# A change to a kernel

A Trainium2 kernel in raw Bass. Each change is traced through the code before it is run; then its result is given, and at the end why.

## The inputs

The reference program's inputs, by name, type and shape:

~~~text
x: float32 [50000, 64]
src: int32 [50000]
dst: int32 [50000]
edge_attr_64: float32 [50000, 64]
edge_type_64: int32 [50000]
L0_gnn_W: float32 [128, 256]
L0_gnn_att: float32 [1, 4, 128]
L0_gnn_bias: float32 [64]
L0_gnn_bn_gamma: float32 [4]
L0_gnn_bn_beta: float32 [4]
L2_gnn_rel_embed: float32 [64, 64]
L2_gnn_W: float32 [64, 64]
L3_gnn_W: float32 [64, 64]
L3_gnn_b: float32 [64]
L3_gnn_Wr: float32 [64, 64]
L3_gnn_br: float32 [64]
~~~

## The kernel

This version passes the check below. Parts that the changes do not touch are left out, as marked.

~~~python
import concourse.bass as bass
from concourse import mybir
from contextlib import ExitStack
P = 128
D = 64
N = 50000
TILES = 392
NPAD = TILES * P
K = 4
CHUNK = K * P
CHUNKS = TILES // K
LAST_REAL = N - (CHUNKS - 1) * CHUNK
NS = {"first": 5, "l0": 5, "l2": 6}
OS = 6
GS = 4
LAG = 2
ROWS = 8
NCHUNKS = TILES // ROWS
SORT_N = 1 << 16
SORT_F = SORT_N // P
HEADS = 4
SPLIT = 32384
NEG_TOP = 0xFFFF - 0x80
POS_OFF = SPLIT - 0x80
BIG = 1e30
CLAMP = 30.0
LOG_TOP = 40.0
LN_EPS = 1e-5
SEGS = 32
SEG_LEN = NPAD // SEGS
STEPS = 2 * TILES
# ... lines 32 to 37 stand in the diff
fp32 = mybir.dt.float32
bf16 = mybir.dt.bfloat16
i32 = mybir.dt.int32
u32 = mybir.dt.uint32
ALU = mybir.AluOpType
ACT = mybir.ActivationFunctionType
AX = mybir.AxisListType.X
def gnn_kernel(nc, x, rec, src, dst, ident, w0, att, bias0, gamma, beta, samehead,
               rel, w2, w3, b3, br3, out):
    ctx = ExitStack()
    def dram(name, shape, dt=fp32):
        return nc.dram_tensor(name, shape, dt, kind="Internal").ap()
    h0 = dram("h0", (NPAD, D))
    h1 = dram("h1", (NPAD, D))
    h2 = dram("h2", (NPAD, D))
    x1 = dram("x1", (NPAD, D))
    x2 = dram("x2", (NPAD, D))
    x3 = dram("x3", (NPAD, D))
    g0 = dram("g0", (NPAD, D))
    rec2 = dram("rec2", (NPAD, 2 * D + 2), i32)
    y2 = dram("y2", (NPAD, D))
    hop0 = dram("hop0", (NPAD, D))
    same_src = dram("same_src", (SORT_N,))
    sp_j = dram("sp_j", (CHUNKS, P, K * HEADS * D))
    logits = dram("logits", (HEADS, NPAD))
    shares = dram("shares", (HEADS, NPAD))
    types_row = dram("types_row", (TILES, P))
    with ctx:
        def sb_in(c, name, shape, dt=fp32):
            return c.enter_context(nc.sbuf_tensor("sb_" + name, shape, dt))
        def ps_in(c, name, shape):
            return c.enter_context(nc.psum_tensor("ps_" + name, shape, fp32))
        def sem_in(c, name):
            return nc.alloc_semaphore(name=name)
        def sb(name, shape, dt=fp32):
            return sb_in(ctx, name, shape, dt)
        def sem(name):
            return ctx.enter_context(nc.semaphore(name))
        by_src = sb("by_src", [P, SORT_F, 3], i32)
        by_dst = sb("by_dst", [P, SORT_F], i32)
        type_of = sb("type_of", [P, TILES])
        inv_cnt = sb("inv_cnt", [P, TILES])
        inv_root = sb("inv_root", [P, TILES])
# ... lines 81 to 86 stand in the diff
        minus_half = sb("minus_half", [P, ROWS])
        ready = sem("ready")
        node_stack = ExitStack()
        node = [sb_in(node_stack, f"node{a}", [P, SORT_F + 2]) for a in range(2)]
        def await_in_loop(eng, semaphore, value):
            eng.wait_ge(semaphore, value)
            eng.sem_inc(ready, 1)
        def fresh(m, slots):
            return isinstance(m, int) and m < slots
        def pipeline(eng, count, parts, slots=2, peel_last=False):
            most = max(lag for _, lag in parts)
            low = (most + 2 * slots - 1) // slots * slots
            high = (count - 1 if peel_last else count) // slots * slots
            def straight(n):
                for f, lag in parts:
                    m = n - lag
                    if 0 <= m < count:
                        f(m, m % slots, m // slots, m < slots)
            for n in range(low):
                straight(n)
            with eng.Fori(low // slots, high // slots) as i:
                for r in range(slots):
                    for f, lag in parts:
                        s = (r - lag) % slots
                        f(i * slots + (r - lag), s, i + (r - lag - s) // slots, False)
            for n in range(high, count + most):
                straight(n)
        def times(s, slots):
            return (CHUNKS - s + slots - 1) // slots
# ... lines 116 to 135 left out
        def node_pass(kind, x_in, x_new, h_new):
# ... lines 137 to 139 left out
            with ExitStack() as c:
# ... lines 141 to 328 left out
                if kind == "l2":
                    @block.tensor
                    def _(pe):
                        pe.wait_ge(consts, 64)
                        def turn(m, s, h, first):
# ... lines 334 to 336 left out
                            for j in range(ROWS // 2):
                                ins = nc.tensor.transpose(ps_yt[:, j * P:(j + 1) * P],
                                                          mi[s][:, 2 * j:2 * j + 2, :].rearrange("p k f -> p (k f)"), eye[:, :])
# ... lines 340 to 348 left out
                        def turn_h(m, s, h, first):
# ... lines 350 to 352 left out
                            for j in range(ROWS // 2):
                                ins = nc.tensor.transpose(ps_ht[:, j * P:(j + 1) * P],
                                                          hn[s][:, 2 * j:2 * j + 2, :].rearrange("p k f -> p (k f)"), eye[:, :])
                            ins.then_inc(fs["ht"], 1)
                        def last(m, s, h, first):
# ... lines 358 to 365 left out
                        pipeline(pe, NCHUNKS, [(turn, 0), (last, 6), (project, 0), (turn_h, 5)], ns)
# ... lines 367 to 377 left out
        far = sb_in(front_stack, "far", [P, TILES], i32)
        far_parts = [sb_in(front_stack, f"far_part{n}", [P, TILES], i32) for n in range(3)]
# ... lines 380 to 386 left out
        def hold(sp, lo, hi):
            for n in range(lo, hi):
                if n < CHUNKS:
                    if n >= FS:
                        sp.wait_ge(held_out[n % FS], 16 * (n // FS))
                    sp.dma_start(held[n % FS].bitcast(i32)[:, :, :], edges_of(rec, n)).then_inc(held_in[n % FS], 16)
                m = n - 3
                if 0 <= m < CHUNKS:
                    sp.wait_ge(held_got[m % FS], 16 * K * (m // FS + 1))
                    sp.dma_start(edges_of(rec2, m), held[m % FS].bitcast(i32)[:, :, :]).then_inc(held_out[m % FS], 16)
# ... lines 397 to 402 left out
        with ExitStack() as c:
            c.enter_context(nc.cleanup_on_exit())
            raw = [sb_in(c, "raw_src", [P, SORT_F], i32), sb_in(c, "raw_dst", [P, SORT_F], i32)]
            slot = sb_in(c, "slot", [P, SORT_F], i32)
            pidi = sb_in(c, "pidi", [P, 1], i32)
            signs_i = sb_in(c, "signs_i", [P, 8], i32)
            signs_t = sb_in(c, "signs_t", [P, 8], i32)
            signs = sb_in(c, "signs", [P, 8])
            key = [[sb_in(c, f"key{a}{b}", [P, SORT_F]) for b in range(2)] for a in range(2)]
            below = [sb_in(c, f"below{a}", [P, SORT_F]) for a in range(2)]
            work = [sb_in(c, f"work{a}", [P, SORT_F]) for a in range(2)]
            high = [sb_in(c, f"high{a}", [P, SORT_F], i32) for a in range(2)]
            same = sb_in(c, "same", [P, SORT_F])
            row_key = sb_in(c, "row_key", [P, SORT_F])
            high_part = [sb_in(c, f"high_part{a}", [P, SORT_F], i32) for a in range(2)]
            low_part = [sb_in(c, f"low_part{a}", [P, SORT_F], i32) for a in range(2)]
            top_part = [sb_in(c, f"top_part{a}", [P, SORT_F], i32) for a in range(2)]
            number = sb_in(c, "number", [P, SORT_F], i32)
# ... lines 421 to 439 left out
            def _(sp):
                sp.dma_start(raw[0][:, :], src.rearrange("(p f) -> p f", p=P)).then_inc(loaded, 16)
                sp.dma_start(raw[1][:, :], dst.rearrange("(p f) -> p f", p=P)).then_inc(loaded, 16)
                sp.dma_start(eye[:, :], ident).then_inc(loaded, 16)
# ... lines 444 to 452 left out
            def _(dve):
                v = nc.vector
                done = [0, 0]
                def link(a, ins):
                    done[a] += 1
                    ins.then_inc(chain[a], 1)
                def after(a):
                    if done[a]:
                        dve.wait_ge(chain[a], done[a])
                dve.wait_ge(far_in, 16)
                v.tensor_scalar(far_parts[0][:, :], far[:, :], 7, 7, ALU.logical_shift_right, ALU.bitwise_and).then_inc(far_made, 1)
# ... lines 464 to 471 left out
                v.tensor_scalar(signs_t[:, 0:1], pidi[:, :], 1, None, ALU.logical_shift_right).then_inc(signed, 1)
# ... lines 473 to 476 left out
                for m in range(1, 8):
                    v.tensor_scalar(signs_i[:, m:m + 1], signs_t[:, 1:2], m - 1, 1, ALU.logical_shift_right,
# ... lines 479 to 484 left out
                for a in range(2):
                    link(a, v.tensor_scalar(below[a][:, :], raw[a][:, :], float(SPLIT), None, ALU.is_lt))
                    link(a, v.tensor_scalar(work[a][:, :], raw[a][:, :], -2.0, float(NEG_TOP + POS_OFF), ALU.mult, ALU.add))
                for a in range(2):
                    after(a)
                    link(a, v.tensor_tensor(work[a][:, :], work[a][:, :], below[a][:, :], ALU.mult))
                for a in range(2):
                    after(a)
                    link(a, v.scalar_tensor_tensor(high[a][:, :], raw[a][:, :], float(-POS_OFF), work[a][:, :],
# ... lines 494 to 497 left out
                for a in range(2):
                    after(a)
                    link(a, v.tensor_tensor(key[a][0].bitcast(i32)[:, :], high[a][:, :], payload[a][:, :], ALU.bitwise_or))
# ... lines 501 to 509 left out
                def stage(a, bit, last):
# ... lines 511 to 513 left out
                    for side, op in ((0, ALU.min), (1, ALU.max)):
                        ins = v.tensor_tensor(tv[:, :, side, :], sv[:, :, 0, :], sv[:, :, 1, :], op)
                        if last:
# ... lines 517 to 560 left out
                for a in range(2):
                    after(a)
                    bits = key[a][at[a]].bitcast(i32)
                    link(a, v.tensor_scalar(high[a][:, :], bits[:, :], 16, None, ALU.logical_shift_right))
                    link(a, v.tensor_scalar(raw[a][:, :], bits[:, :], 0xFFFF, None, ALU.bitwise_and))
                    link(a, v.memset(node[a][:, :], -1.0))
                for a in range(2):
                    after(a)
                    link(a, v.tensor_scalar(below[a][:, :], high[a][:, :], 32768.0, None, ALU.is_ge))
                    link(a, v.tensor_scalar(work[a][:, :], high[a][:, :], -2.0, float(NEG_TOP - POS_OFF), ALU.mult, ALU.add))
                for a in range(2):
                    after(a)
                    link(a, v.tensor_tensor(work[a][:, :], work[a][:, :], below[a][:, :], ALU.mult))
                for a in range(2):
                    after(a)
                    v.scalar_tensor_tensor(node[a][:, 1:SORT_F + 1], high[a][:, :], float(POS_OFF), work[a][:, :],
                                           ALU.add, ALU.add).then_inc(decoded[a], 1)
                def rows(a, to, of):
                    link(a, v.tensor_scalar(high_part[a][:, :], of, 7, 7, ALU.logical_shift_right, ALU.bitwise_and))
                    link(a, v.tensor_scalar(low_part[a][:, :], of, 127, 3, ALU.bitwise_and, ALU.logical_shift_left))
                    after(a)
                    link(a, v.tensor_tensor(high_part[a][:, :], high_part[a][:, :], low_part[a][:, :], ALU.bitwise_or))
                    link(a, v.tensor_scalar(top_part[a][:, :], of, 0x1FC00, None, ALU.bitwise_and))
# ... lines 584 to 600 left out
            def _(pe):
# ... lines 602 to 607 left out
                for k in range(FIRST_CROSS, 17):
                    for half in range(2):
                        n = 2 * (k - FIRST_CROSS) + half
                        for a in range(2):
# ... lines 612 to 615 left out
                            for j in range(4):
                                piece = s[:, j * P:(j + 1) * P] if half == 0 else \
                                    s.rearrange("p (q j) -> p j q", j=4)[:, j, :]
                                ins = nc.tensor.transpose(turned[a][:, j, :], piece, eye[:, :])
# ... lines 620 to 622 left out
                for n, (a, source, _, made) in enumerate(FINALS):
                    pe.wait_ge(decoded[a], made)
                    for j in range(4):
                        ins = nc.tensor.transpose(final[n][:, j, :], source[:, j * P:(j + 1) * P], eye[:, :])
# ... lines 627 to 631 left out
                    at = [(b + k) % 2 for b in at]
                at = [(b + 2) % 2 for b in at]
                for k in range(FIRST_CROSS, 17):
                    for half in range(2):
                        n = 2 * (k - FIRST_CROSS) + half
                        for a in range(2):
                            act.wait_ge(back[a], n + 1)
                            o = key[a][at[a]][:, :]
                            o = o.rearrange("p (q j) -> p j q", j=4) if half == 0 else \
                                o.rearrange("p (j q) -> p j q", j=4)
                            nc.scalar.copy(o, turned[a][:, :, :]).then_inc(moved[a], 1)
                            at[a] = 1 - at[a]
                            at[a] = (at[a] + (k - 7 if half == 0 else 7 + 1)) % 2
                act.wait_ge(decoded[0], 1)
                act.dma_start(node[0][1:P, 0:1], node[0][0:P - 1, SORT_F:SORT_F + 1]).then_inc(shifted, 16)
                act.wait_ge(decoded[0], 2)
                act.dma_start(same_src.rearrange("(p f) -> p f", p=P), same[:, :]).then_inc(flags_out, 16)
                for n, (_, _, target, _) in enumerate(FINALS):
                    act.wait_ge(final_t, n + 1)
                    nc.scalar.copy(target.rearrange("p (q j) -> p j q", j=4), final[n][:, :, :]).then_inc(final_c, 1)
                act.wait_ge(flags_out, 16)
        with ExitStack() as c:
            c.enter_context(nc.cleanup_on_exit())
            HALF = STEPS // 2
            step_i = sb_in(c, "step_i", [P, STEPS], i32)
            step_no = sb_in(c, "step_no", [P, STEPS])
            lane_i = sb_in(c, "lane_i", [P, P], i32)
            tile_i = sb_in(c, "tile_i", [P, 4], i32)
            tile_no = sb_in(c, "tile_no", [P, 4])
# ... lines 661 to 666 stand in the diff
            picked = [[sb_in(c, f"picked{a}{j}", [P, STEPS]) for j in range(4)] for a in range(2)]
            below_end = [sb_in(c, f"below_end{a}", [P, STEPS]) for a in range(2)]
            ends = [sb_in(c, f"ends{a}", [P, 1]) for a in range(2)]
            all_ones = sb_in(c, "all_ones", [P, P])
            ei = [sb_in(c, f"ei{a}", [1, STEPS], i32) for a in range(2)]
            ni = [sb_in(c, f"ni{a}", [1, STEPS], i32) for a in range(2)]
            slot_i = [sb_in(c, f"slot_i{a}", [1, STEPS], i32) for a in range(2)]
            part_i = [sb_in(c, f"part_i{a}", [1, GROUPS // 2], i32) for a in range(2)]
            full_i = [sb_in(c, f"full_i{a}", [1, GROUPS // 2], i32) for a in range(2)]
            ps_tile = [ps_in(c, f"p_tile{a}", [P, 2, 512]) for a in range(2)]
            ps_key = [ps_in(c, f"p_key{a}", [P, 2, 512]) for a in range(2)]
            p_made = sem_in(c, "p_made")
            p_dve = [sem_in(c, f"p_dve{a}") for a in range(2)]
            p_past = [sem_in(c, f"p_past{a}") for a in range(2)]
            p_tile = [sem_in(c, f"p_tile{a}") for a in range(2)]
            p_picked = [sem_in(c, f"p_picked{a}") for a in range(2)]
            p_key = [sem_in(c, f"p_key{a}") for a in range(2)]
            p_taken = [sem_in(c, f"p_taken{a}") for a in range(2)]
            p_ends = [sem_in(c, f"p_ends{a}") for a in range(2)]
            p_turned = [sem_in(c, f"p_turned{a}") for a in range(2)]
            block = c.enter_context(nc.Block())
            v = nc.vector
            @block.gpsimd
            def _(pool):
                for a in range(2):
                    pool.memset(step_table[a][:, :], 0).then_inc(p_made, 1)
                pool.iota(tile_i[:, :], pattern=[[1, 4]], base=0, channel_multiplier=4).then_inc(p_made, 1)
                pool.iota(step_i[:, :], pattern=[[1, STEPS]], base=0, channel_multiplier=0).then_inc(p_made, 1)
                pool.iota(lane_i[:, :], pattern=[[1, P]], base=0, channel_multiplier=0).then_inc(p_made, 1)
                pool.memset(all_ones[:, :], 1.0).then_inc(p_made, 1)
                fetch(pool, FRONT, CHUNKS)
            @block.sync
            def _(sp):
                hold(sp, FRONT, CHUNKS + 3)
# ... lines 701 to 703 left out
            def _(dve):
                done = [0, 0]
                def link(a, ins):
                    done[a] += 1
                    ins.then_inc(p_dve[a], 1)
                def after(a):
                    dve.wait_ge(p_dve[a], done[a])
# ... lines 711 to 714 left out
                for a in sides:
                    after(a)
                    link(a, v.tensor_scalar(last_i[a][:, :], last_i[a][:, :], 7, None, ALU.logical_shift_right))
# ... lines 718 to 720 left out
                link(0, v.tensor_scalar(bound[:, :], pid[:, :], float(ROWS), None, ALU.mult))
                v.tensor_copy(lane[:, :], lane_i[:, :])
                for a in sides:
                    after(a)
                    link(a, v.tensor_copy(last[a][:, :], last_i[a][:, :]))
                for a in sides:
                    after(0)
                    after(a)
                    link(a, v.tensor_tensor(last[a][:, :], last[a][:, :], tile_no[:, :], ALU.add))
                for a in sides:
                    after(a)
                    link(a, v.tensor_scalar(past[a][:, :], step_no[:, :], last[a][:, 0:1], None, ALU.is_gt))
                for j in range(1, 4):
                    for a in sides:
                        after(a)
                        ins = v.scalar_tensor_tensor(past[a][:, :], step_no[:, :], last[a][:, j:j + 1], past[a][:, :], ALU.is_gt, ALU.add)
# ... lines 737 to 740 left out
                for a in sides:
                    dve.wait_ge(p_tile[a], 1)
                    tiles_now = ps_tile[a][:, :, 0:HALF]
# ... lines 744 to 748 left out
                    dve.sem_inc(p_taken[a], 1)
                for a in sides:
                    link(a, v.tensor_tensor(node_tile[a][:, :], step_no[:, :], edge_tile[a][:, :], ALU.subtract))
                for a in sides:
                    after(a)
                    link(a, v.tensor_scalar(below_end[a][:, :], node_tile[a][:, :], bound[:, 0:1], None, ALU.is_lt))
                    link(a, v.tensor_scalar(ei[a][:, :], edge_tile[a][0:1, :], float(TILES - 1), None, ALU.min))
                    link(a, v.tensor_copy(ni[a][:, :], node_tile[a][0:1, :]))
                for a in sides:
                    after(a)
                    v.tensor_reduce(ends[a][:, :], below_end[a][:, :], AX, ALU.add).then_inc(p_ends[a], 1)
                def of_group(t):
                    return t[:, :].rearrange("o (g k) -> o g k", k=8)[:, ::-1, ::-1]
                tables = [step_table[a][:, :].rearrange("o (g r) -> o g r", r=REGS) for a in sides]
                for a in sides:
                    link(a, v.tensor_scalar(tables[a][:, :, 0:8], of_group(ei[a]), float(WIDE), None, ALU.mult))
                    link(a, v.tensor_scalar(slot_i[a][:, :], ni[a][:, :], RING - 1, None, ALU.bitwise_and))
                    link(a, v.tensor_copy(part_i[a][:, :], of_group(ei[a])[:, :, 7]))
                    link(a, v.tensor_scalar(full_i[a][:, :], of_group(ni[a])[:, :, 7], 3, None, ALU.logical_shift_right))
                for a in sides:
                    after(a)
                    link(a, v.tensor_scalar(tables[a][:, :, 12:20], of_group(slot_i[a]), float(P), None, ALU.mult))
                    link(a, v.tensor_scalar(tables[a][:, :, 8], part_i[a][:, :], -1.0, float(TILES), ALU.mult, ALU.add))
                    link(a, v.tensor_scalar(tables[a][:, :, 9], full_i[a][:, :], -1.0, float(NCHUNKS), ALU.mult, ALU.add))
                for a in sides:
                    dve.wait_ge(p_key[a], 1)
                    for h in range(2):
                        link(a, v.scalar_tensor_tensor(near_key[a][:, (1 - h) * HALF:(2 - h) * HALF][:, ::-1],
                                                       node_tile[a][:, h * HALF:(h + 1) * HALF], float(P), ps_key[a][:, h, 0:HALF],
                                                       ALU.mult, ALU.subtract))
# ... lines 779 to 784 stand in the diff
            def _(pe):
                pe.wait_ge(p_made, 6)
                for a in range(2):
                    pe.wait_ge(p_past[a], 1)
                    for h in range(2):
                        ins = nc.tensor.matmul(ps_tile[a][:, h, 0:HALF], all_ones[:, :], past[a][:, h * HALF:(h + 1) * HALF],
                                               start=True, stop=True)
                    ins.then_inc(p_tile[a], 1)
                for a in range(2):
                    for j in range(4):
                        pe.wait_ge(p_picked[a], j + 1)
                        for h in range(2):
                            ins = nc.tensor.matmul(ps_key[a][:, h, 0:HALF], node[a][:, 1 + j * P:1 + (j + 1) * P],
                                                   picked[a][j][:, h * HALF:(h + 1) * HALF], start=(j == 0), stop=(j == 3))
                    ins.then_inc(p_key[a], 1)
# ... lines 800 to 805 stand in the diff
        with ExitStack() as c:
            c.enter_context(nc.cleanup_on_exit())
            cat = [sb_in(c, f"cat{s}", [P, K, 3 * D + 2]) for s in range(GS)]
            ends_row = [sb_in(c, f"ends_row{s}", [P, 4, K], i32) for s in range(GS)]
            xsrc = sb_in(c, "xsrc", [P, CHUNK])
            xdst = [sb_in(c, f"xdst{s}", [P, CHUNK]) for s in range(GS)]
            expd = [sb_in(c, f"expd{q}", [P, K, HEADS * D]) for q in range(2)]
            logd = [sb_in(c, f"logd{q}", [P, K, HEADS * D]) for q in range(2)]
            soft = [sb_in(c, f"soft{s}", [P, K, HEADS * D]) for s in range(GS)]
            both = [sb_in(c, f"both{s}", [P, 2, K, HEADS * D]) for s in range(GS)]
            alpha = [sb_in(c, f"alpha{u}", [P, K * HEADS]) for u in range(2)]
            lrow = [sb_in(c, f"lrow{s}", [K * HEADS, P]) for s in range(GS)]
            w_side = [sb_in(c, f"w_side{q}", [P, HEADS * D]) for q in range(2)]
            att_b = sb_in(c, "att_b", [P, 2, HEADS * D])
            ps_in_side = [ps_in(c, f"in_side{q}", [P, CHUNK]) for q in range(2)]
            ps_side = [ps_in(c, f"side{q}", [P, K, HEADS * D]) for q in range(2)]
            ps_logit = ps_in(c, "logit", [K * HEADS, P])
            ps_att = ps_in(c, "att", [P, 2, HEADS * D])
            a_const = sem_in(c, "a_const")
            a_spread = sem_in(c, "a_spread")
            rec_in = [sem_in(c, f"rec_in{s}") for s in range(GS)]
            a_turned = [sem_in(c, f"a_turned{q}") for q in range(2)]
            a_side = [sem_in(c, f"a_side{q}") for q in range(2)]
            a_proj = [sem_in(c, f"a_proj{q}") for q in range(2)]
            a_exp = [sem_in(c, f"a_exp{q}") for q in range(2)]
            a_log = [sem_in(c, f"a_log{q}") for q in range(2)]
            a_soft = [sem_in(c, f"a_soft{q}") for q in range(2)]
            a_att = [sem_in(c, f"a_att{q}") for q in range(2)]
            a_alpha = sem_in(c, "a_alpha")
# ... lines 835 to 843 left out
            def _(sp):
# ... lines 845 to 856 left out
                pipeline(sp, CHUNKS, [(store, 0), (store_row, 2)], GS)
# ... lines 858 to 861 left out
            def _(pool):
                for m in range(CHUNKS):
# ... lines 864 to 868 left out
                    for k in range(K):
                        pool.indirect_dma_start(cat[s].bitcast(i32)[:, k, D:3 * D + 2], None, rec2,
# ... lines 871 to 875 left out
            def _(pe):
                pe.wait_ge(a_const, 80)
                def turn(q):
                    def part(m, s, h, first):
# ... lines 880 to 882 left out
                        for k in range(K):
                            ins = nc.tensor.transpose(ps_in_side[q][:, k * P:(k + 1) * P], cat[s][:, k, q * D:(q + 2) * D], eye[:, :])
# ... lines 885 to 896 left out
                def logit(m, s, h, first):
# ... lines 898 to 900 left out
                    nc.tensor.transpose(ps_logit[:, :], alpha[s % 2][:, :], eye[:, :]).then_inc(a_logit, 1)
                pipeline(pe, CHUNKS, [(project(0), 1), (turn(0), 0), (project(1), 2), (turn(1), 1), (logit, 4)], GS)
            @block.scalar
            def _(act):
# ... lines 905 to 921 left out
                def keep(m, s, h, first):
                    act.wait_ge(rec_in[s], h * (32 * K) + 32 * K)
                    act.wait_ge(a_rows, m * 5 + 5)
                    ends_of = cat[s].bitcast(i32)
# ... lines 926 to 932 left out
                pipeline(act, CHUNKS, [(logit_row, 5), (exp_log(0), 1), (sides, 0), (exp_log(1), 2), (keep, 1)], GS)
            @block.vector
            def _(dve):
# ... lines 936 to 962 left out
                def rows(m, s, h, first):
# ... lines 964 to 966 left out
                    of = cat[s].bitcast(i32)[:, :, 3 * D]
                    r = ends_row[s]
                    v.tensor_scalar(r[:, 0, :], of, 7, 7, ALU.logical_shift_right, ALU.bitwise_and).then_inc(a_rows, 1)
                    v.tensor_scalar(r[:, 1, :], of, 127, 3, ALU.bitwise_and, ALU.logical_shift_left).then_inc(a_rows, 1)
                    dve.wait_ge(a_rows, m * 5 + 2)
                    v.tensor_tensor(r[:, 0, :], r[:, 0, :], r[:, 1, :], ALU.bitwise_or).then_inc(a_rows, 1)
                    v.tensor_scalar(r[:, 3, :], of, 0x1FC00, None, ALU.bitwise_and).then_inc(a_rows, 1)
# ... lines 974 to 978 left out
                pipeline(dve, CHUNKS, [(rows, 0), (choose(0), 1), (choose(1), 2), (logit_of, 3), (side, 1)], GS)
        share_stack = ExitStack()
        share = sb_in(share_stack, "share", [P, TILES, HEADS])
        with ExitStack() as c:
# ... lines 983 to 1042 left out
            def _(pe):
                for j in range(4):
                    w = min(P, TILES - j * P)
                    ins = nc.tensor.transpose(ps_t[0:w, j, :], type_of[:, j * P:j * P + w], eye[:, :])
# ... lines 1047 to 1052 left out
                for n in range(4):
                    pe.wait_ge(m_to_pe, 2 * n + 3)
                    nc.tensor.transpose(ps_r[:, 0:P], col[:, 8:9], eye[:, :])
                    nc.tensor.transpose(ps_r[:, P:2 * P], col[:, 9:10], eye[:, :]).then_inc(m_from_pe, 1)
# ... lines 1057 to 1059 left out
                for g in range(4):
                    for h in range(HEADS):
                        ins = nc.tensor.transpose(ps_share[g][:, h, 0:QUARTER], turned[:, g, h, :], eye[0:QUARTER, 0:QUARTER])
# ... lines 1063 to 1084 left out
            def _(dve):
# ... lines 1086 to 1090 left out
                def to_act(n=1):
                    for _ in range(n):
                        dve.sem_inc(m_to_act, 1)
                        cnt["a"] += 1
                        dve.wait_ge(m_from_act, cnt["a"])
                def to_pe():
                    dve.sem_inc(m_to_pe, 1)
# ... lines 1098 to 1106 left out
                dve.sem_inc(m_first, 1)
# ... lines 1108 to 1112 left out
                dve.sem_inc(m_first, 1)
# ... lines 1114 to 1123 left out
                def scan(o, keep, add, op1, n, reverse):
# ... lines 1125 to 1132 left out
                    for h in range(HEADS):
# ... lines 1134 to 1137 left out
                        to, of = ((0, SEGS - 1), (1, SEGS)) if reverse else ((1, SEGS), (0, SEGS - 1))
                        op(v.tensor_copy(stretches(3, *to, r=False), stretches(2, *of, r=False)))
# ... lines 1140 to 1154 left out
                op(v.scalar_tensor_tensor(z[:, :], s3[:, :], 1.0 / HEADS, s2[:, :], ALU.mult, ALU.mult))
                dve.sem_inc(m_done, 1)
        def sum_by(side, name, table=None, kept=None):
            width = D if name in ("msg", "hop0", "hop1") else WIDE
            normed = name in ("msg", "mean")
            HB = 4
            XS = 4
            LANDS = LAG + 2
            with ExitStack() as c:
                c.enter_context(nc.cleanup_on_exit())
                rows = sb_in(c, f"rows_{name}", [P, TILES, WIDE]) if kept is None else kept
                dist = [sb_in(c, f"dist_{name}{s}", [P, 4, P]) for s in range(2)]
                hot = [sb_in(c, f"hot_{name}{s}", [P, 4, P]) for s in range(HB)]
                blank = sb_in(c, f"blank_{name}", [P, 4 * P])
                ob = [sb_in(c, f"ob_{name}{s}", [P, ROWS, D]) for s in range(XS)]
                if name == "msg":
                    SJ = 3
                    sj = [sb_in(c, f"sj{s}", [P, K, HEADS, D]) for s in range(SJ)]
                    pair = [sb_in(c, f"pair{u}", [P, K, 2, D]) for u in range(2)]
                    bias_b = sb_in(c, "bias_b", [P, D])
                    s_sj = [sem_in(c, f"s_sj{s}") for s in range(SJ)]
                    s_bias = sem_in(c, "s_bias")
                    s_share = sem_in(c, "s_share")
                    s_pair = sem_in(c, "s_pair")
                    s_empty = sem_in(c, "s_empty")
                ring = ps_in(c, f"ring_{name}", [P, RING, P])
                s_blank = sem_in(c, f"{name}_blank")
                s_in = [sem_in(c, f"{name}_in{s}") for s in range(LANDS)]
                s_landed = sem_in(c, f"{name}_landed")
# ... lines 1184 to 1189 stand in the diff
                if name in ("mean", "att", "hop1"):
                    x_in = [sb_in(c, f"x_in_{name}{s}", [P, ROWS, D]) for s in range(XS)]
                if name == "msg":
                    x_in = ob
                if name in ("msg", "mean", "att", "hop1"):
                    s_x_in = [sem_in(c, f"x_in_{name}{s}") for s in range(XS)]
                if name == "att":
                    edge = sb_in(c, "y_edge", [P, 1])
                    top = sb_in(c, "y_top", [P, 2])
                    top_row = sb_in(c, "y_top_row", [1, 4])
                    ones_row = sb_in(c, "y_ones_row", [1, P])
                    floor = sb_in(c, "y_floor", [P, 1])
                    den = [sb_in(c, f"y_den{u}", [P, 2, ROWS]) for u in range(2)]
                    ps_top = ps_in(c, "y_top", [P, 512])
                    s_edge = sem_in(c, "y_edge")
                    s_top = sem_in(c, "y_top")
                    s_row = sem_in(c, "y_row")
                    s_most = sem_in(c, "y_most")
                    s_power = sem_in(c, "y_power")
                    s_floor = sem_in(c, "y_floor")
                    s_den = sem_in(c, "y_den")
                if name == "msg":
                    near = ps_in(c, "near", [P, 512])
                    odd = sb_in(c, "odd", [P, 2 * ROWS, 3])
                    gap = sb_in(c, "gap", [P, 2, 2 * ROWS])
                    back = [sb_in(c, f"back{r}", [P, 2 * ROWS]) for r in range(3)]
                    more = [sb_in(c, f"more{r}", [P, 2 * ROWS]) for r in range(3)]
                if normed:
                    hn = [sb_in(c, f"x_hn{s}_{name}", [P, ROWS, D]) for s in range(XS)]
# ... lines 1219 to 1222 left out
                if name == "mean":
                    part = [sb_in(c, f"x_part{u}_{name}", [P, 2 * ROWS, 6]) for u in range(2)]
                    tiny = {n: sb_in(c, f"x_{n}_{name}", [P, 2 * ROWS]) for n in
                            ("gap", "sum", "both", "mu", "gap2", "dev", "var", "ra", "ta", "sa", "rb", "tb", "sb", "rc", "tc", "sc", "rstd")}
                    half_bits = sb_in(c, f"x_half_bits_{name}", [P, 2 * ROWS], i32)
                    guess = sb_in(c, f"x_guess_{name}", [P, 2 * ROWS], i32)
# ... lines 1229 to 1232 left out
                def _(pool):
# ... lines 1234 to 1240 left out
                    if name == "msg":
                        def load_rows(n):
                            pool.dma_start(sj[n % SJ][:, :, :, :].rearrange("p k h f -> p (k h f)"), sp_j[CHUNKS - 1 - n]).then_inc(s_sj[n % SJ], 16)
                        for n in range(SJ):
                            load_rows(n)
                        for n in range(CHUNKS + 2):
                            if n < CHUNKS:
                                m = CHUNKS - 1 - n
                                pool.wait_ge(s_sj[n % SJ], 16 * (n // SJ + 1))
                                now = sj[n % SJ][:, :, :, :].rearrange("p k h f -> p (k h) f")
                                pool.tensor_tensor(now, now, share[:, m * K:(m + 1) * K, :].rearrange("p k (h o) -> p (k h) o", o=1)
                                                   .to_broadcast([P, K * HEADS, D]), ALU.mult).then_inc(s_share, 1)
                            if 0 <= n - 1 < CHUNKS:
                                o = n - 1
                                pool.wait_ge(s_share, o + 1)
                                if o >= 2:
                                    pool.wait_ge(s_landed, (o - 1) * K)
                                pool.tensor_tensor(pair[o % 2][:, :, :, :], sj[o % SJ][:, :, 0:2, :], sj[o % SJ][:, :, 2:4, :],
                                                   ALU.add).then_inc(s_pair, 1)
                            if 0 <= n - 2 < CHUNKS:
                                o = n - 2
                                m = CHUNKS - 1 - o
                                pool.wait_ge(s_pair, o + 1)
                                pool.tensor_tensor(rows[:, m * K:(m + 1) * K, 0:D], pair[o % 2][:, :, 0, :], pair[o % 2][:, :, 1, :],
                                                   ALU.add).then_inc(s_landed, K)
                            if 0 <= n - 1 and n - 1 + SJ < CHUNKS:
                                pool.wait_ge(s_pair, n)
                                load_rows(n - 1 + SJ)
                        return
# ... lines 1270 to 1277 stand in the diff
                            landed(n - LAG)
                    for n in range(TILES - LAG, TILES):
                        landed(n)
                @block.scalar
                def _(act):
                    def apart(g, s, h, first):
                        if not fresh(g, 2):
                            act.wait_ge(s_hot, g - 1)
                        for k in range(4):
                            ins = nc.scalar.activation(dist[s % 2][:, k, :], lane[:, :], ACT.Abs, bias=near_key[side][:, bass.ds(g * 4 + k, 1)])
                        ins.then_inc(s_dist, 1)
                    def match(g, s, h, first):
                        act.wait_ge(s_dist, g + 1)
                        if not first:
                            act.wait_ge(s_step, g * 4 + 4 - 4 * HB)
                        nc.scalar.activation(hot[s][:, :, :], dist[s % 2][:, :, :], ACT.Relu, bias=1.0, scale=-1.0).then_inc(s_hot, 1)
                    if name == "att":
                        act.wait_ge(s_most, 1)
                        nc.scalar.activation(top_row[:, 1:2], top_row[:, 0:1], ACT.Exp).then_inc(s_power, 1)
                    pipeline(act, GROUPS, [(match, 1), (apart, 0)], HB)
                    if name == "mean":
                        act.wait_ge(s_h, NCHUNKS)
                        nc.scalar.activation(inv_root[:, :], inv_cnt[:, :], ACT.Sqrt).then_inc(s_root, 1)
                @block.tensor
                def _(pe):
                    pe.wait_ge(s_blank, 2 if name == "mean" else 1)
                    for b in range(RING // 4):
                        ins = nc.tensor.matmul(ring[:, 4 * b:4 * b + 4, :].rearrange("p a f -> p (a f)"), blank[:, 0:P], blank[:, :],
                                               start=True, stop=True)
                    ins.then_inc(s_empty if name == "msg" else s_clear, 2)
                    if name == "att":
                        pe.wait_ge(s_top, 2)
                        nc.tensor.transpose(ps_top[0:1, 0:P], top[:, 1:2], eye[:, :]).then_inc(s_row, 1)
# ... lines 1311 to 1316 stand in the diff
                        _, at = nc.values_load_multi_w_load_instructions(
                            step_table[side][0:1, bass.ds(g * REGS + lo, hi - lo)], engines=(mybir.EngineType.PE,), min_val=0,
                            max_val=TILES * WIDE, skip_runtime_bounds_check_because="the plan bounds each entry")
                        return at
                    def step(g, s, h, first):
                        at = read(g, 0, 12)
                        to = read(g, 12, 20)
                        if kept is None:
# ... lines 1325 to 1330 stand in the diff
                            nc.tensor.matmul(slots[:, bass.ds(slot, width)], hot[2 * s + k // 4][:, k % 4, :], flat[:, bass.ds(of, width)],
                                             start=False, stop=False, skip_group_check=True).then_inc(s_step, 1)
                    pipeline(pe, GROUPS // 2, [(step, 0)], HB // 2)
                @block.vector
                def _(dve):
                    v.memset(blank[:, :], 0.0).then_inc(s_blank, 1)
                    ends = {}
                    def complete(m):
                        if m % 4 == 3 or m == NCHUNKS - 1:
                            _, four = nc.values_load_multi_w_load_instructions(
                                chunk_end[side][0:1, m - m % 4:m - m % 4 + 4], engines=(mybir.EngineType.DVE,), min_val=0, max_val=STEPS,
                                skip_runtime_bounds_check_because="a count of steps")
                            ends.update({m - m % 4 + i: e for i, e in enumerate(four)})
                        await_in_loop(dve, s_step, nc.s_assert_within(ends[m], 1, STEPS))
                    def sums(m):
                        return ring[:, m % 2 * ROWS:(m % 2 + 1) * ROWS, :]
                    if name == "att":
                        v.tensor_reduce(top[:, 0:1], scores[:, 0:N // P], AX, ALU.max).then_inc(s_top, 1)
                        dve.wait_ge(s_edge, 1)
                        dve.wait_ge(s_top, 1)
                        v.tensor_tensor(top[:, 1:2], top[:, 0:1], edge[:, :], ALU.max).then_inc(s_top, 1)
                        dve.wait_ge(s_row, 1)
                        v.tensor_reduce(top_row[:, 0:1], ps_top[0:1, 0:P], AX, ALU.max).then_inc(s_most, 1)
                        dve.wait_ge(s_row, 2)
                        v.tensor_scalar(floor[:, :], ps_top[:, 256:257], 1e-10, None, ALU.mult).then_inc(s_floor, 1)
                        dve.wait_ge(s_floor, 1)
                        for n in range(NCHUNKS):
                            m = NCHUNKS - 1 - n
# ... lines 1359 to 1401 left out
                    def link(ins):
                        done[0] += 1
                        ins.then_inc(s_tiny, 1)
                    def after():
                        dve.wait_ge(s_tiny, done[0])
                    def spread_over(t, o):
                        return t[:, o * ROWS:(o + 1) * ROWS].rearrange("p (k o) -> p k o", o=1).to_broadcast([P, ROWS, D])
                    for u in range((NCHUNKS + 1) // 2 if name == "msg" else 0):
# ... lines 1410 to 1440 left out
                        link(v.tensor_scalar(half.bitcast(i32), var.bitcast(i32), 1, None, ALU.logical_shift_right))
                        after()
                        link(v.tensor_scalar(first_root.bitcast(i32), half.bitcast(i32), ROOT_GUESS, None, ALU.add))
                        after()
                        root, four = first_root, 1.0
                        for r in range(3):
                            link(v.reciprocal(back[r][:, 0:n], root))
                            after()
                            link(v.scalar_tensor_tensor(more[r][:, 0:n], back[r][:, 0:n], four, var, ALU.mult, ALU.mult))
# ... lines 1450 to 1452 left out
                            root, four = roots[r], four * 4.0
# ... lines 1454 to 1465 left out
                    for u in range((NCHUNKS + 1) // 2 if name == "mean" else 0):
# ... lines 1467 to 1504 left out
                        link(v.tensor_scalar(half_bits[:, 0:n], tiny["var"].bitcast(i32)[:, 0:n], 1, None, ALU.logical_shift_right))
# ... lines 1506 to 1508 left out
                        root, four = guess.bitcast(fp32)[:, 0:n], 1.0
                        for r in "abc":
                            link(v.reciprocal(t["r" + r], root))
                            after()
                            link(v.scalar_tensor_tensor(t["t" + r], t["var"], four, t["r" + r], ALU.mult, ALU.mult))
# ... lines 1514 to 1516 left out
                            root, four = t["s" + r], four * 4.0
# ... lines 1518 to 1569 left out
        with ExitStack() as c:
# ... lines 1571 to 1596 left out
            def _(sp):
# ... lines 1598 to 1602 left out
                pipeline(sp, CHUNKS, [(load, 0)], HS)
            @block.gpsimd
            def _(pool):
                def landed(n):
                    pool.wait_ge(b_in[n % LANDS], 16 * (n // LANDS + 1))
                    pool.sem_inc(b_landed, 1)
                n = 0
                for m in range(CHUNKS):
                    if m >= HS:
                        pool.wait_ge(b_pre, m + 1 - HS)
                    for end, of in ((hs[m % HS], SRC), (kept, DST)):
                        for t in range(m * K, (m + 1) * K):
                            pool.indirect_dma_start(end[:, t % K if of == SRC else t, 0:D], None, h2,
                                                    bass.IndirectOffsetOnAxis(by_src[:, t, of:of + 1], 0)).then_inc(b_in[n % LANDS], 16)
# ... lines 1617 to 1622 left out
            def _(pe):
                pe.wait_ge(b_rel, 16)
                def ends(m, s, h, first):
# ... lines 1626 to 1629 left out
                    nc.tensor.matmul(ps_g[s % 2][:, 0, :, :].rearrange("p k f -> p (k f)"), eye[:, :],
# ... lines 1631 to 1635 left out
                pipeline(pe, CHUNKS, [(ends, 0)], HS)
            @block.vector
            def _(dve):
# ... lines 1639 to 1656 left out
                pipeline(dve, CHUNKS, [(types, 0), (gated, 1), (weigh, 2)], HS)
                dve.wait_ge(b_row, CHUNKS)
            @block.scalar
            def _(act):
# ... lines 1661 to 1668 left out
                pipeline(act, CHUNKS, [(tanh, 0), (power, 1)], HS)
# ... lines 1670 to 1674 left out
def _layouts(a):
# ... lines 1676 to 1694 left out
    return {
        "x": pad(np.asarray(a["x"]), NPAD, 0).reshape(NCHUNKS, ROWS, P, D).transpose(0, 2, 1, 3).reshape(NPAD, D), "rec": rec,
        "src": pad(src, SORT_N, N), "dst": pad(dst, SORT_N, N), "ident": np.eye(P, dtype=f),
# ... lines 1698 to 1719 left out
~~~

## The check

Each version is built for the chip and then run in the instruction-level simulator with its race detector on. The run must end, and the outputs must be finite and agree with the reference within bounds. A version can fail by a data race, a semaphore race, a deadlock, NaN or inf, wrong values, a read of memory that it has not written, or a refusal by the build. The simulator fills memory that was never written with NaN and refuses most reads of bytes that still belong to an earlier tile.

## Change 1, to the kernel above

~~~diff
--- before.py
+++ after.py
@@ -32,6 +32,7 @@
 GROUPS = STEPS // 4
 REGS = 20
 RING = 16
+PACE = 3
 WIDE = D + 1
 ROOT_GUESS = float(0x1FBD1DF5)
 EDGE, SRC, DST = range(3)
@@ -81,6 +82,7 @@
         near_key = [sb(f"near_key{a}", [P, STEPS]) for a in range(2)]
         step_table = [sb(f"step_table{a}", [1, GROUPS // 2 * REGS], i32) for a in range(2)]
         chunk_end = [sb(f"chunk_end{a}", [1, 64], i32) for a in range(2)]
+        pace = sb("pace", [1, P], i32)
         lane = sb("lane", [P, P])
         eye = sb("eye", [P, P])
         pid = sb("pid", [P, 1])
@@ -661,6 +663,7 @@
             last_i = [sb_in(c, f"last_i{a}", [P, 4], i32) for a in range(2)]
             last = [sb_in(c, f"last{a}", [P, 4]) for a in range(2)]
             bound = sb_in(c, "bound", [P, 1])
+            pace_parts = [sb_in(c, f"pace_part{n}", [1, P], i32) for n in range(2)]
             past = [sb_in(c, f"past{a}", [P, STEPS]) for a in range(2)]
             edge_tile = [sb_in(c, f"edge_tile{a}", [P, STEPS]) for a in range(2)]
             node_tile = [sb_in(c, f"node_tile{a}", [P, STEPS]) for a in range(2)]
@@ -779,6 +782,11 @@
                 for a in sides:
                     dve.wait_ge(p_turned[a], 1)
                     link(a, v.tensor_scalar(chunk_end[a][:, :], ps_tile[a][0:1, 0, 0:64], -1.0, float(STEPS), ALU.mult, ALU.add))
+                link(1, v.tensor_scalar(pace_parts[0][:, :], ps_tile[1][0:1, 1, 0:P], -1.0, float(STEPS - 1), ALU.mult, ALU.add))
+                after(1)
+                link(1, v.tensor_scalar(pace_parts[1][:, 0:CHUNKS], pace_parts[0][:, 0:CHUNKS], 3, None, ALU.logical_shift_right))
+                after(1)
+                link(1, v.tensor_scalar(pace[:, 0:CHUNKS], pace_parts[1][:, 0:CHUNKS], 1.0, 1.0, ALU.mult, ALU.add))
                 for a in sides:
                     after(a)
             @block.tensor
@@ -800,6 +808,8 @@
                 for a in range(2):
                     pe.wait_ge(p_ends[a], 1)
                     pe.wait_ge(p_taken[a], 1)
+                    if a == 1:
+                        nc.tensor.transpose(ps_tile[a][0:1, 1, 0:P], last[a][:, 3:4], eye[:, :])
                     nc.tensor.transpose(ps_tile[a][0:1, 0, 0:P], ends[a][:, 0:1], eye[:, :]).then_inc(p_turned[a], 1)
         front_stack.close()
         node_stack.close()
@@ -1184,6 +1194,7 @@
                 s_dist = sem_in(c, f"{name}_dist")
                 s_hot = sem_in(c, f"{name}_hot")
                 s_step = sem_in(c, f"{name}_step")
+                s_walk = sem_in(c, f"{name}_walk")
                 s_clear = sem_in(c, f"{name}_clear")
                 s_ob = sem_in(c, f"{name}_ob")
                 s_ob_out = [sem_in(c, f"{name}_ob_out{s}") for s in range(XS)]
@@ -1270,8 +1281,17 @@
                     def landed(n):
                         pool.wait_ge(s_in[n % LANDS], 16 * (n // LANDS + 1))
                         pool.sem_inc(s_landed, 1)
+                    four = {}
                     for n in range(TILES):
                         t = TILES - 1 - n
+                        below = t // 4 + PACE - 1
+                        if t % 4 == 3 and below < CHUNKS - 1:
+                            if below // 4 not in four:
+                                _, now = nc.values_load_multi_w_load_instructions(
+                                    pace[0:1, below // 4 * 4:below // 4 * 4 + 4], engines=(mybir.EngineType.Pool,), min_val=0,
+                                    max_val=STEPS, skip_runtime_bounds_check_because="a count of groups")
+                                four = {below // 4: now}
+                            await_in_loop(pool, s_walk, nc.s_assert_within(four[below // 4][below % 4], 1, STEPS // 8 + 1))
                         pool.indirect_dma_start(rows[:, t, 0:D], None, table,
                                                 bass.IndirectOffsetOnAxis(by_dst[:, t:t + 1], 0)).then_inc(s_in[n % LANDS], 16)
                         if n >= LAG:
@@ -1311,6 +1331,7 @@
                         pe.wait_ge(s_edge, 2)
                         pe.wait_ge(s_power, 1)
                         nc.tensor.matmul(ps_top[:, 256:257], ones_row[:, :], top_row[:, 1:2], start=True, stop=True).then_inc(s_row, 1)
+                    pe.sem_inc(s_walk, 1)
                     flat = rows[:, :, :].rearrange("p t f -> p (t f)")
                     slots = ring[:, :, :].rearrange("p a f -> p (a f)")
                     def read(g, lo, hi):
@@ -1325,6 +1346,7 @@
                             await_in_loop(pe, s_landed, nc.s_assert_within(at[8], 1, TILES))
                         await_in_loop(pe, s_clear, nc.s_assert_within(at[9], 1, NCHUNKS))
                         await_in_loop(pe, s_hot, g * 2 + 2)
+                        pe.sem_inc(s_walk, 1)
                         for k in range(8):
                             of = nc.s_assert_within(at[k], 0, (TILES - 1) * WIDE, skip_runtime_bounds_check_because="a tile's place")
                             slot = nc.s_assert_within(to[k], 0, (RING - 1) * P, skip_runtime_bounds_check_because="a slot's place")
~~~

### Trace

1. The hunks, in order.
 - `PACE = 3`: a constant.
 - `pace`: a new [1, 128] int32 SBUF tensor in the outer context.
 - `pace_parts`: two [1, 128] int32 tensors in the plan block.
 - DVE, plan block: three linked instructions that read `ps_tile[1][0:1, 1, 0:P]` and write `pace_parts` and then `pace`.
 - PE, plan block: one extra transpose of `last[1][:, 3:4]` into bank 1 of `ps_tile[1]`.
 - `s_walk`: a new semaphore for each `sum_by`.
 - Pool gather loop: register loads from `pace` and waits on `s_walk`.
 - PE: `sem_inc(s_walk, 1)` once before the walk, and once per trip of `step`.

2. The added transpose. Input [128, 1] with `eye` gives output [1, 128], the shape of the neighbouring transpose of `ends`. `ps_tile[a]` is [P, 2, 512] fp32, so index 1 is its own 2 KiB bank. Could DVE still be reading the old tile counts there? PE waits `p_taken[1]` first, which DVE increments after its use of `tiles_now`; some lines between are left out, but the same wait must protect bank 0. Is `last[1]` finished? PE waits `p_ends[1]`, set by a `tensor_reduce` that follows the `after(1)` waits covering the add into `last[1]`. Both orders are closed by those waits.

3. DVE reads bank 1 after `dve.wait_ge(p_turned[1], 1)`. The increment sits on the second transpose only. The Trainium skill's TensorE page says that matmuls start and complete in program order, so the first transpose has landed too. PE has no later write in that block to collide with these reads. Closed.

4. The arithmetic. `last[1][p, 3]` is the merge step at which dst edge tile 4p+3 ends: its last node tile plus the tile number. For p = 97 the padding node 50000 lies in tile 390, so the value is at most 391 + 390 = 781, and 783 - 781 = 2. For p = 0 the result is at most 780. All are non-negative for p below 98. For p = 127 the sum can be 390 + 511 = 901, giving -118, but the shift takes only `0:CHUNKS`. Is the chain ordered? `after(1)` stands between the three instructions, and the closing `after(a)` covers the last. Integers this small are exact in fp32. The bytes written are `pace[0, 0:98]`; columns 98 to 127 are not written by any printed line.

5. What the value means. A reversed step r belongs to group r >> 3, and `pace` is that group G plus 1. PE's first `s_walk` increment gives 1; after group g has passed its waits, `s_walk` is g + 2. A wait for G + 1 therefore asks that group G - 1 was admitted, or only the first increment when G = 0. The largest value is 780 >> 3 = 97, plus 1 = 98; PE reaches 99 over GROUPS // 2 = 98 trips. The bound STEPS // 8 + 1 = 99 holds.

6. Can Pool and PE block each other? Pool stops at t = 4c+3 with below = c + 2. For below = 96, t = 379 and n = 12: tiles 391 to 380 are issued and `landed` has run for n = 0 to 9, so `s_landed` is 10. Group G - 1 lies wholly before the first reversed use of tile 4·96+3 = 387, so its lowest edge tile is at least 388 and its `at[8]` is at most 392 - 388 = 4. In a middle trip, below = 50: t = 195, n = 196, landed 194, needed at most 392 - 204 = 188. At the end, below = 2: t = 3, n = 388, landed 386, needed at most 380. There is always a margin of 6. `s_hot` comes from ACT, and `s_clear` from DVE fed by `s_step`. Neither waits on Pool in the printed lines. No cycle closes.

7. Is `pace` of the right side? The gather indexes `by_dst[:, t]`, and `pace` comes from side 1, the dst order. "msg" returns before this loop. The call sites are left out; a gather in dst order fits side 1.

8. Semaphore race on `s_walk`? Only PE increments it, always by 1 in program order, and Pool waits with `ge`. `await_in_loop` here also increments `ready` from Pool; PE and DVE share it too, and no printed line waits on it. Closed.

9. Pool's register load: `pace[0:1, below // 4 * 4:below // 4 * 4 + 4]`. The first trip has below = 96, so below // 4 = 24 and the slice is columns 96 to 99. Column 96 is the one used. Column 97 is written. Who writes 98 and 99? The only writer is `pace[:, 0:CHUNKS]` with CHUNKS = 98, so it stops at column 97. There is no memset of `pace`. The load asks for all four values, so it reads 8 bytes that were never written, although `four[24]` is used only at index 0.

10. Does another use escape this the same way? `chunk_end` is [1, 64] and is written in full from `ps_tile[a][0:1, 0, 0:64]`, so its load of columns 48 to 51 is all written. `step_table` has 20 columns per group, of which DVE writes 0 to 9 and 12 to 19; `read(g, 0, 12)` also loads 10 and 11. Those are covered by `pool.memset(step_table[a][:, :], 0)` in the plan block. Both loaded tables are thus fully initialised over the loaded range, and `pace` is not. `skip_runtime_bounds_check_because` concerns the range of the value and writes nothing.

11. Remaining loads: below // 4 from 23 down to 0 covers columns 0 to 95, all written. The load at columns 96 to 99 is reached in the first gathering `sum_by`, at n = 12, on every schedule.

12. Weighing. The pacing logic, the waits and the PSUM accesses hold. The one fault is the read of `pace[0, 98:100]`, certain on every run and met on the first Pool load. The two values are never used, so numbers would not go wrong; the failure would come only from the check's rule on unwritten memory. The remaining doubt is whether an int32 register load is policed by that rule. The forecast is a refused read of unwritten bytes.

Verdict before the run: it reads memory that it has not written, or goes out of bounds (chance of passing: 27 in 100).

### Result

The version read memory that it had not written, or went out of bounds.

~~~text
RuntimeError: Attempt to read data for sbuf tensor sb_pace (id: 17) accessed memory that's partially uninitialized
~~~

## Trying a fix

Step 9 found this fault. `sb_pace` is the tensor `pace`, and "partially uninitialized" fits the load of columns 96 to 99, where only 96 and 97 are written. Columns from `CHUNKS` on need defined bytes, best supplied by DVE, whose closing `after(1)` covers the write.

~~~diff
--- before.py
+++ after.py
@@ -783,4 +783,5 @@
                     dve.wait_ge(p_turned[a], 1)
                     link(a, v.tensor_scalar(chunk_end[a][:, :], ps_tile[a][0:1, 0, 0:64], -1.0, float(STEPS), ALU.mult, ALU.add))
+                link(1, v.memset(pace[:, CHUNKS:P], 0))
                 link(1, v.tensor_scalar(pace_parts[0][:, :], ps_tile[1][0:1, 1, 0:P], -1.0, float(STEPS - 1), ALU.mult, ALU.add))
                 after(1)
~~~

The memset writes columns 98 to 127 and the last `tensor_scalar` writes 0 to 97, so every loaded column is defined and the two writes share no byte. `link` counts the new instruction and `after(1)` waits for it; Pool loads only in a later block. A zero lies within the load's stated range. No space is added. The first Pool load stopped the run, so the pacing waits are still untested and carry the remaining risk. Chance of passing: 86 in 100.

The patched version passed the check.

The run confirms that defined bytes in columns 98 to 127 remove the refusal, and that the pacing waits, not reached before, end with right values in the check; the patched version was not run on a chip. The patch satisfies the check's rule: the load stays as wide and now reads only written words. It changes no value that a wait uses, so beyond the added memset the program does the same as before and only the check is quieted. It gives up no part of the pacing and adds one small DVE instruction. No other printed place needs mending.

## Why change 1 failed

The rule comes from the check: every byte that a register load reads must have been written, used or not. Before the change there was no `pace` and no load of it.

On a chip the two stray words would only enter registers that no wait consults: `four[24]` is indexed at `below % 4` = 0 alone, and the runtime bounds check is skipped. By the code, only the checker objects; not run on a chip.

The trace in hindsight. The forecast was right, and step 9 decided it.

The counts of step 6, checked again: it says "landed 194" for below = 50. At t = 195, n = 196, the `landed` calls of earlier trips cover n = 0 to 193, which is 194, so that number holds; the same count gives 10 at n = 12 and 386 at n = 388. The need 392 - 388 = 4 holds too.

Step 2 rested on left-out lines around `tiles_now`, and step 7 on the unseen call sites. The patched version keeps both as they were and passed, so the check found no fault in either. The first result settles the doubt in step 12, whether an int32 register load is policed: it is.

To carry over. When a new table is loaded into registers in fixed groups, round the last group up and check that the table is written over every loaded column, including those whose values are never used.
